# A change to a kernel

A Trainium2 kernel in Tile. Each change is traced through the code before it is run; then its result is given, and at the end why.

## The inputs

The reference program's inputs, by name, type and shape:

~~~text
x: float32 [8, 512, 32, 32]
L0_conv_Wq: float32 [512, 512]
L0_conv_bq: float32 [512]
L0_conv_Wk: float32 [512, 512]
L0_conv_bk: float32 [512]
L0_conv_Wv: float32 [512, 512]
L0_conv_bv: float32 [512]
L0_conv_Wp: float32 [512, 512]
L0_conv_bp: float32 [512]
L1_conv_g_w: float32 [256, 512]
L1_conv_g_b: float32 [256]
L1_conv_theta_w: float32 [256, 512]
L1_conv_theta_b: float32 [256]
L1_conv_phi_w: float32 [256, 512]
L1_conv_phi_b: float32 [256]
L1_conv_W_w: float32 [512, 256]
L1_conv_W_b: float32 [512]
L1_conv_gamma: float32 [512]
L1_conv_beta: float32 [512]
~~~

## The kernel

This version passes the check below. Parts that the changes do not touch are left out, as marked.

~~~python
from contextlib import ExitStack
import concourse.bass as bass
import concourse.tile as tile
from concourse import mybir
from concourse.masks import make_identity
from concourse._compat import with_exitstack
F32 = mybir.dt.float32
I32 = mybir.dt.int32
AF = mybir.ActivationFunctionType
ALU = mybir.AluOpType
AX = mybir.AxisListType
PSUM = bass.MemoryType.PSUM
DRAM = bass.MemoryType.DRAM
P = 128
HEADS = 8
# ... lines 16 to 22 left out
def unshifted(ctx: ExitStack, tc: tile.TileContext, a: dict, out: bass.AP):
    nc = tc.nc
    B, C, H, W = a["x"].shape
    N = H * W
    CC = C // P
    NB = N // P
    NH = N // 512
    D = C // HEADS
    SCALE = float(D) ** -0.5
    NPAIR = HEADS // 2
    CI = a["WgT"].shape[1]
    IC = CI // P
    LATE = 3
    WARM = 8
    LAG = 2
    const = ctx.enter_context(tc.tile_pool(name="const", bufs=1))
    small = ctx.enter_context(tc.tile_pool(name="small", bufs=4))
    xp = ctx.enter_context(tc.tile_pool(name="xp", bufs=2))
    mats = ctx.enter_context(tc.tile_pool(name="mats", bufs=1))
# ... lines 42 to 48 stand in the diff
    dram2 = ctx.enter_context(tc.tile_pool(name="dram2", bufs=2, space=DRAM))
    x_v = a["x"].rearrange("b (cc p) h w -> b p cc (h w)", p=P)
    out_v = out.rearrange("b (cc p) h w -> b p cc (h w)", p=P)
    def pe(ins):
        tc.keep_in_program_order(ins)
    dve = sp = pe
    free = ["s0", "s1", "s2", "s3"]
    def bank(tag, name):
        return psum.tile([P, 2, 512], F32, tag=tag, name=name)
    def next_bank(name):
        free.append(free.pop(0))
# ... lines 60 to 62 left out
    def load_x(b):
        t = xp.tile([P, CC, N], F32, tag="x", name=f"x_{b}")
# ... lines 65 to 67 left out
    def load_col(name, dma):
        t = const.tile(list(a[name].shape), F32, tag=name, name=name)
        dma.dma_start(t, a[name])
        return t
    turned = {n: a[n].rearrange("(c p) f -> p c f", p=P) for n in ("WqT", "WvT", "WkT", "WpT", "WgT")}
    theta, phi = (a[n].rearrange("(c p) f -> p c f", p=P) for n in ("WthetaT", "WphiT"))
    kept, corner = {}, {}
    def quarter(name, m, k):
        ks = slice(k * CC // 2, (k + 1) * CC // 2)
        if name == "tp":
            return (theta, phi)[m][:, ks, :]
        half = turned[name].shape[2] // 2
        return turned[name][:, ks, m * half:(m + 1) * half]
    def weight_sums(w, a21):
        for to, l, r, op in ((3, a21, w[:, 2], ALU.add), (4, w[:, 3], w[:, 0], ALU.subtract),
                             (5, w[:, 0], a21, ALU.subtract), (6, w[:, 1], w[:, 4], ALU.subtract)):
            nc.vector.tensor_tensor(w[:, to], l, r, op)
    queue = ["WqT", "WkT", "WvT"]
# ... lines 86 to 93 stand in the diff
        rest[name] = t[:, 14 * half:]
        return t, t[:, :14 * half].rearrange("p (i k f) -> p i k f", i=7, k=2)
    def load_w(dma):
        if not queue:
            return
        name = queue.pop(0)
        half = quarter(name, 0, 0).shape[2]
        t, w = weights_tile(name, half)
        loaded.append((name, w))
        if name in kept:
            of = kept["plain"] if name == "WpT" and len(queue) == 2 else kept[name]
            ins = dma.dma_start(t[:, :of.shape[1]], of)
# ... lines 106 to 109 left out
        for to, m, k in ((w[:, 0], 0, 0), (w[:, 1], 0, 1), (w[:, 2], 1, 1), (corner[name], 1, 0)):
            dma.dma_start(to, quarter(name, m, k))
    def weights(name, sums_done=False):
        n, w = loaded.pop(0)
        assert n == name
        if name not in kept:
            if not sums_done:
                weight_sums(w, corner[name])
            if name not in ("WqT", "WkT"):
                keep("plain" if name == "WpT" else name, w)
        return w
    def keep(name, w):
# ... lines 122 to 132 stand in the diff
                nc.vector.tensor_tensor(to, l, r, op)
        kept[name] = dram.tile([P, WIDTH], F32, tag=f"kept_{name}", name=f"kept_{name}")
        nc.sync.dma_start(kept[name][:, :14 * w.shape[3]], w.rearrange("p i k f -> p (i k f)"))
        nc.sync.dma_start(kept[name][:, 14 * w.shape[3]:], rest[name])
    def join_bias(w):
        t = block("wp_bv")
        half = C // 2
        for m, quarters in enumerate(((w[:, 0], w[:, 1]), (corner["WpT"], w[:, 2]))):
            to, one = (t[:, i, m * half:(m + 1) * half] for i in range(2))
            for c in range(CC):
                nc.gpsimd.tensor_scalar(one if c else to, quarters[c // 2][:, c % 2, :], bv[:, c:c + 1], 1.0,
                                        ALU.mult, ALU.mult)
                if c:
                    nc.gpsimd.tensor_tensor(to, to, one, ALU.add)
        ps = next_bank("pbp")[:, 0, :CC]
        for oc in range(CC):
            pe(nc.tensor.matmul(ps[:, oc:oc + 1], t[:, 0, oc * P:(oc + 1) * P], ones, start=True, stop=True,
                                skip_group_check=True))
        nc.vector.tensor_tensor(bp, bp, ps, ALU.add)
    def data_sums(quarters, name, which=(1, 2, 3, 4), **how):
        data = dict(zip(("11", "12", "21", "22"), quarters), name=name)
        more_sums(data, which, **how)
        return data
    def more_sums(data, which, pin=lambda ins: None):
        for i in which:
            l, r = {1: ("12", "11"), 2: ("22", "t1"), 3: ("22", "12"), 4: ("21", "t2")}[i]
            data[f"t{i}"] = block(f"t{i}_{data['name']}")
            pin(nc.vector.tensor_tensor(data[f"t{i}"], data[l], data[r], ALU.subtract))
    def inner_sums(data, which, pin=lambda ins: None):
        d, name = data[which], f"{which}_{data['name']}"
        b11, b12, b21, b22 = (d[:, k, h * 256:(h + 1) * 256] for k in range(2) for h in range(2))
        t = block(f"i_{name}").rearrange("p a (b n) -> p (a b) n", b=2)
        pin(nc.vector.tensor_tensor(t[:, 0], b12, b11, ALU.subtract))
        pin(nc.vector.tensor_tensor(t[:, 1], b22, t[:, 0], ALU.subtract))
        pin(nc.vector.tensor_tensor(t[:, 2], b22, b12, ALU.subtract))
        pin(nc.vector.tensor_tensor(t[:, 3], b21, t[:, 1], ALU.subtract))
        data[f"inner {which}"] = {"11": b11, "21": b21, "22": b22, **{f"t{i + 1}": t[:, i] for i in range(4)}}
    def quarters_of(t):
        return [t[:, k * CC // 2:(k + 1) * CC // 2, h * 512:(h + 1) * 512] for k in range(2) for h in range(NH)]
    SEVEN = (("11", 0, "11", 0, (("11", True),)), ("s1t1", 3, "t1", 1, (("22", True),)),
             ("s2t2", 4, "t2", 0, (("12", True),)), ("s4", 6, "22", 1, (("12", False),)),
             ("s3t3", 5, "t3", 0, (("22", False),)), ("12", 1, "21", 2, (("11", False),)),
             ("t4", 2, "t4", 0, (("21", True),)))
# ... lines 176 to 189 stand in the diff
                    c = rows(q).start + int(to[0]) - 1
                    at = cols(q).start + (int(to[1]) - 1) * 256
                    (first if is_first and begins else add)((slice(c, c + 1), slice(at, at + 256)), ps)
                yield
    def seven(name, w, data, positions_out, first, add, between=None, early=False,
              by_chunk=False, inner=None):
        nk, half = w.shape[2], w.shape[3]
# ... lines 197 to 207 stand in the diff
            ps, d = slots[s], data[di]
            if positions_out:
                parts = [(ps.rearrange("p h (i f) -> p (h i) f", f=half)[:, i, :], i * half // 512,
                          lambda k, i=i: d[:, k, i * P:(i + 1) * P], lambda k: w[:, wi, k, :])
                         for i in range(512 // P)]
            else:
                parts = [(ps[:, m, :], m, lambda k, m=m: w[:, wi, k, m * P:(m + 1) * P], lambda k: d[:, k, :])
                         for m in range(half // P)]
            work = [(*part, k) for part in parts for k in range(nk)]
            if by_chunk and n == 0:
                work.sort(key=lambda one: one[4])
            for to_ps, at, lhsT, rhs, k in work:
# ... lines 220 to 228 stand in the diff
    def rows(q):
        return q[0] if isinstance(q[0], slice) else slice((int(q[0]) - 1) * CC // 2, int(q[0]) * CC // 2)
    def cols(q):
        return q[1] if isinstance(q[1], slice) else slice((int(q[1]) - 1) * 512, int(q[1]) * 512)
    def add_to(t, pin=lambda ins: None):
        def add(q, ps):
            at = t[:, rows(q), cols(q)]
            pin(nc.vector.tensor_tensor(at, at, ps if len(ps.shape) == 3 else ps.unsqueeze(1), ALU.add))
        return add
    xt = xp.tile([P, CC, N], F32, tag="x", name="x_0")
    heads = const.tile([P, P], F32, tag="heads", name="heads")
    nc.vector.memset(heads, 0.0)
    _, w_first = weights_tile("WqT", C // 2)
    loaded.append((queue.pop(0), w_first))
    corner["WqT"] = block("a21_WqT")[:, :, :C // 2]
    for x_part, w_part in (((0, 1, 0), (w_first[:, 0], 0, 0, 0, 1)), ((1, 2, 0), (w_first[:, 0], 0, 0, 1, 2)),
                           ((2, 4, 0), (w_first[:, 1], 0, 1, 0, 2)), ((0, 2, 1), (w_first[:, 2], 1, 1, 0, 2)),
                           ((2, 4, 1), (corner["WqT"], 1, 0, 0, 2))):
        c0, c1, h = x_part
        at = slice(h * 512, (h + 1) * 512)
        nc.sync.dma_start(xt[:, c0:c1, at], x_v[0, :, c0:c1, at])
        to, m, k, c0, c1 = w_part
        nc.scalar.dma_start(to[:, c0:c1], quarter("WqT", m, k)[:, c0:c1])
    ps = next_bank("warm_ps")[:, 0, :]
    for i in range(WARM):
        pe(nc.tensor.matmul(ps[:, :P], heads, heads, start=True, stop=True))
    bq, bk = load_col("bq", nc.scalar), load_col("bk", nc.scalar)
# ... lines 256 to 260 left out
    stats = const.tile([P, CC, B * NH, 6], F32, tag="stats", name="stats")
    folds = const.tile([P, D], F32, tag="folds", name="folds")
    nc.vector.memset(folds, 0.0)
    for i in range(4):
        nc.vector.memset(folds[i * P // 4:(i + 1) * P // 4, i * D // 4:(i + 1) * D // 4], 1.0)
    folds8 = const.tile([P, D], F32, tag="folds8", name="folds8")
    nc.gpsimd.memset(folds8, 0.0)
    nc.gpsimd.affine_select(out=folds8, in_=folds8, compare_op=ALU.is_gt, fill=1.0, base=1 - P // 8,
                            pattern=[[-P // 8, 8], [0, D // 8]], channel_multiplier=1)
    nc.gpsimd.affine_select(out=folds8, in_=folds8, compare_op=ALU.is_ge, fill=0.0, base=0,
                            pattern=[[-P // 8, 8], [0, D // 8]], channel_multiplier=1)
    for j in range(2):
        nc.vector.memset(heads[j * D:(j + 1) * D, j * D:(j + 1) * D], 1.0)
    mv = const.tile([P, CC, 2], F32, tag="mv", name="mv")
    gates = const.tile([P, B * NPAIR], F32, tag="gates", name="gates")
    ngamma = const.tile([P, CC], F32, tag="ngamma", name="ngamma")
    spill = [dram.tile([P, CC, N], F32, tag=f"spill{b}", name=f"spill{b}") for b in range(B - LATE + 1)]
    spill_g = {b: dram.tile([P, IC * N + IC * C], F32, tag=f"spillg{b}", name=f"spillg{b}")
               for b in range(B - LATE, B - 1)}
    def halves(t):
        return t.rearrange("p (h n) -> p h n", h=NH)
    def heads_of(b, what, w, bias, data, pin=lambda ins: None, later=None, **how):
        t = mats.tile([P, CC, N], F32, tag=what, name=f"{what}_{b}")
        peak = small.tile([P, CC], F32, tag=f"peak_{what}", name=f"peak_{what}_{b}")
        def first(q, ps):
            if isinstance(q[0], slice):
                c = q[0].start
                nc.scalar.activation(t[:, c, q[1]], ps, AF.Identity, bias=bias[:, c:c + 1])
                return
            for m in range(2):
                c = rows(q).start + m
                if how.get("early") and q == "21":
                    nc.vector.tensor_scalar(t[:, c, cols(q)], ps[:, m, :], bias[:, c:c + 1], 1.0, ALU.add, ALU.mult)
                else:
                    nc.scalar.activation(t[:, c, cols(q)], ps[:, m, :], AF.Identity, bias=bias[:, c:c + 1])
        seven(f"p{what}_{b}", w, data, False, first, add_to(t, pin), **how)
        def peaks():
            for c in range(CC):
                ins = nc.vector.tensor_reduce(peak[:, c:c + 1], t[:, c, :], AX.X, ALU.max, apply_absolute_value=True)
                if b == 0:
                    dve(ins)
        if later is None:
            peaks()
        else:
            later.append(peaks)
        return t, peak
    def values(b, w, data, between=None):
        v = mats.tile([P, NB, C], F32, tag="v", name=f"v_{b}")
        def at(q):
# ... lines 310 to 312 left out
        seven(f"pv_{b}", w, data, True, lambda q, ps: nc.scalar.copy(at(q), as_v(ps)),
              lambda q, ps: dve(nc.vector.tensor_tensor(at(q), at(q), as_v(ps), ALU.add)), between)
        return v
    def bound_scores(b, q, k, peak_q, peak_k):
        nc.vector.tensor_tensor(peak_q, peak_q, peak_k, ALU.mult)
        ps = next_bank(f"bound_{b}")[:, 0, :]
        pe(nc.tensor.matmul(ps[:, :CC], heads, peak_q, start=True, stop=True))
        gate = gates[:, b * NPAIR:(b + 1) * NPAIR]
        nc.vector.tensor_scalar(gate, ps[:, :CC], BOUND / SCALE, 1.0, ALU.is_le, ALU.mult)
        for p in range(NPAIR):
            nc.gpsimd.tensor_scalar(q[:, p, :], q[:, p, :], gate[:, p:p + 1], 1.0, ALU.mult, ALU.mult)
    def columns(ps, lhsT, rhs):
        for j in range(2):
            pe(nc.tensor.matmul(ps[j * D:(j + 1) * D, :], lhsT, rhs(j), start=True, stop=True, skip_group_check=True))
    def attention(b, q, k, v, near_end, make_f=None):
        units = [(p, h) for p in range(NPAIR) for h in range(NH)]
        steps = [(u, m) for u in range(len(units)) for m in range(NB)]
        es, accs, sums, folded, o = {}, {}, {}, {}, {}
        rows = {}
        tags = list(free)
        def part(u):
            p, h = units[u]
            return o["o"][:, p, h * 512:(h + 1) * 512]
        def scores(i):
            u, m = steps[i]
            p, h = units[u]
            ps = bank(tags[(0, 1, 3)[i] if i < 3 else (i + 1) % 2], f"ps_{b}_{u}_{m}")
            for j in range(2):
                r = slice(j * D, (j + 1) * D)
                for c in range(2):
                    keys = slice(m * P + c * P // 2, m * P + (c + 1) * P // 2)
                    pe(nc.tensor.matmul(ps[c * P // 2:(c + 1) * P // 2, j, :], k[r, p, keys],
                                        q[r, p, h * 512:(h + 1) * 512], start=True, stop=True, skip_group_check=True))
            e = block(f"e_{b}_{u}_{m}")
            nc.scalar.activation(e, ps, AF.Exp, scale=SCALE)
            es[u, m] = e
            if m == 1:
                accs[u] = w3.tile([P, 2, 512], F32, tag="acc", name=f"acc_{b}_{u}")
                nc.vector.tensor_tensor(accs[u], es[u, 0], e, ALU.add)
            elif m > 1:
                ins = nc.vector.tensor_tensor(accs[u], accs[u], e, ALU.add)
                if i == len(steps) - 1 and not make_f:
                    dve(ins)
            if m == NB - 1 and u == len(units) - 1 and make_f:
# ... lines 357 to 359 left out
        def weighted(i):
            u, m = steps[i]
            p, _ = units[u]
            if m == 0:
                sums[u] = bank(tags[2 + u % 2], f"po_{b}_{u}")
            ps, e = sums[u], es.pop((u, m))
            for r in range(2):
                keys = slice(r * P // 2, (r + 1) * P // 2)
                for j in range(2):
                    pe(nc.tensor.matmul(ps[j * D:(j + 1) * D, r, :], v[keys, m, (2 * p + j) * D:(2 * p + j + 1) * D],
                                        e[keys, j, :], start=(m == 0), stop=(m == NB - 1), skip_group_check=True))
            if m == NB - 1:
                if not o:
                    o["o"] = mats.tile([P, CC, N], F32, tag="o", name=f"o_{b}")
                nc.scalar.copy(part(u), ps[:, 0, :])
                ins = nc.vector.tensor_tensor(part(u), part(u), ps[:, 1, :], ALU.add)
                if i == len(steps) - 1 and not make_f:
                    dve(ins)
        def together(to, parts):
            nc.sync.dma_start(to, parts[0])
            for part_of in parts[1:]:
# ... lines 381 to 417 stand in the diff
            d = dram2.tile([16, 512], F32, tag="den", name=f"den_d_{b}")
            nc.sync.dma_start(d, ri.rearrange("(a s) n -> a s n", a=16)[:, 0, :])
# ... lines 420 to 431 stand in the diff
            return d.rearrange("(j i) n -> j (i n)", j=2)
        def rows_of(g, d):
            if "all" not in rows:
                rows["all"] = foldp.tile([P, 8, 512], F32, tag="fold", name=f"r_{b}")
            rows[g] = rows["all"][:, 4 * g:4 * g + 4, :].rearrange("q i n -> q (i n)")
            for j in range(2):
                sp(nc.sync.dma_start(rows[g][j * D:(j + 1) * D, :], d[j].partition_broadcast(D)))
        def normalize(d):
            for g in range(2):
                if g not in rows:
                    rows_of(g, d[g])
            r = rows["all"]
            def products():
                for g in range(2):
                    for h in range(NH):
                        at = o["o"][:, 2 * g:2 * g + 2, h * 512:(h + 1) * 512]
                        dve(nc.vector.tensor_tensor(at, at, r[:, 4 * g + h:4 * g + 4:2, :], ALU.mult))
            return products
        for i in range(len(steps) + LAG):
            if i < len(steps):
                scores(i)
            if make_f and i == 2:
                make_f(bank(tags[2], f"pf_{b - 1}"))
            if i in ((len(steps) - 5, len(steps) - 3) if make_f else (len(steps) - 2,)):
# ... lines 456 to 458 left out
            if make_f and i == 46:
                first_den = denominators(0, bank(tags[2], f"den_{b}_0")[:, 0, :])
        free[:] = tags
        if make_f:
            return o["o"], lambda ps: denominators(1, ps), lambda d: normalize((first_den, d))
        return o["o"], all_denominators, normalize
    def project(b, xt, o, w, between, data=None):
        def first(q, ps):
            if isinstance(q[0], slice):
                ps = ps.unsqueeze(1)
            for m in range(ps.shape[1]):
                c = rows(q).start + m
                at = xt[:, c, cols(q)]
                ins = nc.vector.scalar_tensor_tensor(at, ps[:, m, :], bp[:, c:c + 1], at, ALU.add, ALU.add)
                if b == B - 1 and q == "11":
                    dve(ins)
        seven(f"pp_{b}", w, data or data_sums(quarters_of(o), f"o_{b}"), False, first, add_to(xt), between,
              early=b == B - 1, inner="WpT" if 0 < b < B - 1 else None)
    def theta_phi(b, w, data, between):
        tp = mats.tile([P, NB, 2 * CI], F32, tag="o", name=f"tp_{b}")
        def at(q):
            return tp[:, (int(q[1]) - 1) * NB // 2:int(q[1]) * NB // 2, (int(q[0]) - 1) * CI:int(q[0]) * CI]
        def as_tp(ps):
            return ps.rearrange("p h (i f) -> p (h i) f", f=CI)
        def first(q, ps):
            ins = nc.vector.tensor_tensor(at(q), as_tp(ps), tpb[:, int(q[0]) - 1].to_broadcast([P, NB // 2, CI]),
                                          ALU.add)
            if q == "11":
                dve(ins)
        seven(f"ptp_{b}", w, data, True, first,
              lambda q, ps: nc.vector.tensor_tensor(at(q), at(q), as_tp(ps), ALU.add),
              {0: lambda: "t3" in data or more_sums(data, (3, 4), pin=dve), **between})
        return tp
    def make_f(b, tp, ps):
        f = rest["WgT"][:, :IC * CI].rearrange("p (c d) -> p c d", c=IC)
        ps = ps[:, 0, :].rearrange("p (c d) -> p c d", c=IC)
        for c in range(IC):
            for i in range(NB):
                pe(nc.tensor.matmul(ps[:, c, :], tp[:, i, c * P:(c + 1) * P], tp[:, i, CI:],
# ... lines 498 to 500 left out
    def nonlocal_(b, xt, data, f, wg, before_wf, between=None):
        ww = block(f"ww_{b}")
        nc.sync.dma_start(ww, a["WwT"].rearrange("(c p) f -> p c f", p=P))
        g = [w3.tile([P, N], F32, tag="acc", name=f"g_{b}_{d}") for d in range(IC)]
# ... lines 505 to 509 left out
        def first(q, ps):
            d = int(q[0]) - 1
            if between and q == "21":
                nc.vector.tensor_scalar(part(q), ps[:, 0, :], gb[:, d:d + 1], 1.0, ALU.add, ALU.mult)
            else:
                nc.scalar.activation(part(q), ps[:, 0, :], AF.Identity, bias=gb[:, d:d + 1])
        seven(f"pg_{b}", wg, data, False, first,
              lambda q, ps: nc.vector.tensor_tensor(part(q), part(q), ps[:, 0, :], ALU.add),
              between or {5: f_meanwhile}, early=bool(between))
# ... lines 519 to 521 left out
        for d in range(IC):
            ps = next_bank(f"pwf_{b}_{d}")[:, 0, :]
# ... lines 524 to 526 left out
        if b >= B - LATE:
            late[b] = xt, g, wf
            return
        half = C // 2
# ... lines 531 to 535 left out
        b11, b12, b21, b22 = (g[k][:, h * 512:(h + 1) * 512] for k in range(2) for h in range(NH))
        for to, l, r in ((t[0], b12, b11), (t[1], b22, t[0]), (t[2], b22, b12), (t[3], b21, t[1])):
            nc.vector.tensor_tensor(to, l, r, ALU.subtract)
        for to, l, r, op in ((3, wf[:, 0, half:], w[2], ALU.add), (4, w[3], w[0], ALU.subtract),
                             (5, w[0], wf[:, 0, half:], ALU.subtract), (6, w[1], w[4], ALU.subtract)):
            nc.vector.tensor_tensor(w[to], l, r, op)
        class Blocks:
            shape = (P, 7, 1, half)
            def __getitem__(self, at):
                _, i, k, m = at
                return w[i][:, m]
        def first_z(q, ps):
            for m in range(2):
                c = rows(q).start + m
                at = xt[:, c, cols(q)]
                nc.vector.scalar_tensor_tensor(at, ps[:, m, :], wb[:, c:c + 1], at, ALU.add, ALU.add)
        data = {"11": b11, "21": b21, "22": b22, "t1": t[0], "t2": t[1], "t3": t[2], "t4": t[3]}
        data = {n: d.rearrange("p (k n) -> p k n", k=1) for n, d in data.items()}
        seven(f"pz_{b}", Blocks(), data, False, first_z, add_to(xt))
        for oc in range(CC):
            for h in range(NH):
                nc.vector.bn_stats(stats[:, oc, b * NH + h, :], xt[:, oc, h * 512:(h + 1) * 512])
            nc.sync.dma_start(spill[b][:, oc, :], xt[:, oc, :])
    late, z = {}, {}
    def put_away(b):
        xt, g, wf = late[b]
        spill_dma = sp if b == B - 2 else lambda ins: None
        for d in range(IC):
            spill_dma(nc.sync.dma_start(spill_g[b][:, d * N:(d + 1) * N], g[d]))
        spill_dma(nc.sync.dma_start(spill_g[b][:, IC * N:], wf))
    def take_back(b):
        t = wr.tile([P, IC * N + IC * C], F32, tag="w", name=f"gwf_{b}")
        nc.sync.dma_start(t, spill_g[b])
        late[b] = (late[b][0], [t[:, d * N:(d + 1) * N] for d in range(IC)],
                   t[:, IC * N:].rearrange("p (d c) -> p d c", d=IC))
    def reload(b, pool, tag):
        t = pool.tile([P, CC, N], F32, tag=tag, name=f"z_{b}")
        for cc in range(CC):
            sp(nc.sync.dma_start(t[:, cc, :], spill[b][:, cc, :]))
        z[b] = [t[:, cc, :] for cc in range(CC)]
    def reload_chunks(b):
        z[b] = []
        for cc in range(CC):
# ... lines 579 to 585 stand in the diff
        for d in range(IC):
            for h in range(h0, h1):
                pe(nc.tensor.matmul(ps[:, h - h0, :], wf[:, d, oc * P:(oc + 1) * P], g[d][:, h * 512:(h + 1) * 512],
                                    start=(d == 0), stop=(d == IC - 1), skip_group_check=True))
        def sums():
# ... lines 591 to 610 stand in the diff
        nc.scalar.activation(std, mv[:, oc, 1:2], AF.Sqrt, bias=eps)
        dve(nc.vector.tensor_tensor(shift, mv[:, oc, 0:1], ngamma[:, oc:oc + 1], ALU.mult))
        return std, shift
    def finish(oc, gs, shift):
        dve(nc.vector.reciprocal(gs, gs))
        dve(nc.vector.scalar_tensor_tensor(shift, shift, gs, beta[:, oc:oc + 1], ALU.mult, ALU.add))
# ... lines 617 to 627 stand in the diff
    for to, l, r, op in ((t[0], b12, b11, ALU.subtract), (w[:, 3], a21, w[:, 2], ALU.add),
                         (w[:, 4], w[:, 3], w[:, 0], ALU.subtract), (t[1], b22, t[0], ALU.subtract),
                         (w[:, 6], w[:, 1], w[:, 4], ALU.subtract), (t[2], b22, b12, ALU.subtract),
                         (w[:, 5], w[:, 0], a21, ALU.subtract), (t[3], b21, t[1], ALU.subtract)):
        dve(nc.vector.tensor_tensor(to, l, r, op))
    data = {"11": b11, "21": b21, "22": b22, "t1": t[0], "t2": t[1], "t3": t[2], "t4": t[3]}
    q, peak_q = heads_of(0, "q", weights("WqT", True), bq, data, early=True, by_chunk=True)
    keep_inner("WqT", w_first)
    load_w(nc.sync)
    bv, bp, gb, wb, gamma, beta = (load_col(n, nc.sync) for n in ("bvc", "bp", "gb", "Wb", "gamma", "beta"))
    nc.vector.tensor_scalar(ngamma, gamma, -1.0, 1.0, ALU.mult, ALU.mult)
# ... lines 639 to 641 left out
    w = weights("WkT")
    k, peak_k = heads_of(0, "k", w, bk, data)
    keep_inner("WkT", w)
    load_w(nc.sync)
    v = values(0, weights("WvT"), data, {3: lambda: bound_scores(0, q, k, peak_q, peak_k)})
    load_w(nc.sync)
    held = {}
    for b in range(B):
        last = b == B - 1
        nxt = {}
        if not last:
            nxt["x"] = load_x(b + 1)
# ... lines 654 to 659 stand in the diff
                more_sums(nxt["data"], (2,))
            else:
                more_sums(nxt["data"], (3, 4), dve)
        def held_f(ps):
            held["f"] = make_f(b - 1, held["tp"], ps)
        o, denominators, normalize = attention(b, q, k, v, near_end, held_f if last else None)
        between = None
        if not last:
            inner_sums(nxt["data"], "21", dve)
            more_sums(nxt["data"], (3, 4), dve)
            later = []
            q, peak_q = heads_of(b + 1, "q", weights("WqT"), bq, nxt["data"], dve, inner="WqT",
                                 later=later,
                                 between={1: lambda: inner_sums(nxt["data"], "t4", dve)})
            load_w(nc.sync)
            def norm():
                nxt["products"] = normalize(denominators(next_bank(f"den_{b}")[:, 0, :]))
            v = values(b + 1, weights("WvT"), nxt["data"], {1: norm, 2: later[0], 5: lambda: nxt["products"]()})
            load_w(nc.sync)
            def sums_of_o():
# ... lines 680 to 686 stand in the diff
        else:
# ... lines 688 to 694 stand in the diff
            for i, tag in enumerate("vqk"):
                reload(i, mats, tag)
            reload(3, foldp, "fold")
        w = weights("WpT")
        if b == 0:
            join_bias(w)
        project(b, xt, o, w, between, nxt.get("o"))
        if b == 0:
            keep_inner("WpT", w)
        load_w(nc.sync)
        if b == B - LATE:
            for cc in range(CC):
                nc.sync.dma_start(spill[b][:, cc, :], xt[:, cc, :])
        data = data_sums(quarters_of(xt), f"x1_{b}", (1, 2, 3, 4) if last else (1, 2))
        if last:
# ... lines 710 to 722 stand in the diff
            held.update(x=xt, tp=tp)
        else:
            nonlocal_(b, xt, data, lambda ps: make_f(b, tp, ps), weights("WgT"), before_wf)
            load_w(nc.sync)
            if b in spill_g:
                put_away(b)
        xt = nxt.get("x")
    last_z()
    good = const.tile([P, 1], F32, tag="good", name="good")
    nc.vector.tensor_reduce(good, gates, AX.X, ALU.min)
    ps = next_bank("count")[:, 0, :]
# ... lines 734 to 739 left out
def shifted(ctx: ExitStack, tc: tile.TileContext, a: dict, out: bass.AP):
    nc = tc.nc
    B, C, H, W = a["x"].shape
    N = H * W
    CC, NB, NH, D = C // P, N // P, N // 512, C // HEADS
    CI = a["WgT"].shape[1]
    IC = CI // P
    const = ctx.enter_context(tc.tile_pool(name="gconst", bufs=1))
    work = ctx.enter_context(tc.tile_pool(name="gwork", bufs=1))
    two = ctx.enter_context(tc.tile_pool(name="gtwo", bufs=2))
    ps2 = ctx.enter_context(tc.tile_pool(name="gps2", bufs=2, space=PSUM))
    ps1 = ctx.enter_context(tc.tile_pool(name="gps1", bufs=2, space=PSUM))
    dram = ctx.enter_context(tc.tile_pool(name="gdram", bufs=1, space=DRAM))
    x_v = a["x"].rearrange("b (cc p) h w -> b p cc (h w)", p=P)
    out_v = out.rearrange("b (cc p) h w -> b p cc (h w)", p=P)
    def load_w(name):
        k, m = a[name].shape
# ... lines 757 to 759 left out
    def load_col(name):
        t = const.tile(list(a[name].shape), F32, tag=name, name=f"g_{name}")
        nc.sync.dma_start(t, a[name])
        return t
    def load_row(name):
        t = const.tile([P, a[name].shape[0]], F32, tag=name, name=f"g_{name}")
        nc.sync.dma_start(t, a[name].partition_broadcast(P))
        return t
    wq, wk, wv, wp, wth, wph, wg, ww = (
        load_w(n) for n in ("WqT", "WkT", "WvT", "WpT", "WthetaT", "WphiT", "WgT", "WwT"))
    bq, bk, bp, gb, wb, gamma, beta = (load_col(n) for n in ("bq", "bk", "bp", "gb", "Wb", "gamma", "beta"))
# ... lines 771 to 775 left out
    stats_d = dram.tile([B, P, CC, NH, 6], F32, tag="stats", name="g_stats")
    def mm(n, pairs, name):
        ps = ps1.tile([P, 512], F32, tag="mm", name=name)
        for i, (l, r) in enumerate(pairs):
            nc.tensor.matmul(ps[:, :n], l, r, start=(i == 0), stop=(i == len(pairs) - 1))
        return ps[:, :n]
    def image(b):
        xt = work.tile([P, CC, N], F32, tag="x", name="g_x")
        nc.sync.dma_start(xt, x_v[bass.ds(b, 1)].rearrange("b p cc n -> p (b cc) n"))
        v = work.tile([P, NB, C], F32, tag="v", name="g_v")
        o = work.tile([P, CC, N], F32, tag="o", name="g_o")
        for i in range(NB):
            ps = mm(C, [(xt[:, c, i * P:(i + 1) * P], wv[:, c, :]) for c in range(CC)], "g_pv")
            nc.vector.tensor_tensor(v[:, i, :], ps, bv, ALU.add)
# ... lines 790 to 824 left out
        for oc in range(CC):
# ... lines 826 to 832 left out
        for t, w, bias in ((th, wth, thb), (ph, wph, phb)):
# ... lines 834 to 851 left out
        for oc in range(CC):
# ... lines 853 to 872 left out
    gs = const.tile([P, CC], F32, tag="gs", name="g_gs")
    nc.vector.tensor_tensor(gs, rstd, gamma, ALU.mult)
    with tc.For_i(0, B, 1) as b:
        t = work.tile([P, CC, N], F32, tag="x", name="g_z")
        at = out_v[bass.ds(b, 1)].rearrange("b p cc n -> p (b cc) n")
# ... lines 878 to 883 left out
def kernel(**inputs):
# ... lines 885 to 891 left out
    def columns(v):
        return np.ascontiguousarray(np.asarray(v).reshape(-1, P).T)
# ... lines 894 to 926 left out
~~~

## The check

Each version is built for the chip and then run in the instruction-level simulator with its race detector on. The run must end, and the outputs must be finite and agree with the reference within bounds. A version can fail by a data race, a semaphore race, a deadlock, NaN or inf, wrong values, a read of memory that it has not written, or a refusal by the build. The simulator fills memory that was never written with NaN and refuses most reads of bytes that still belong to an earlier tile. Tile gives a tile its slot at its first write; tiles of one tag take their slots in the order in which the code first writes them, while other ready work may be reordered; a deadlock over slots is found when the kernel is built.

## Change 1, to the kernel above

~~~diff
--- before.py
+++ after.py
@@ -42,7 +42,6 @@
     wr = ctx.enter_context(tc.tile_pool(name="wr", bufs=2))
     w3 = ctx.enter_context(tc.tile_pool(name="w3", bufs=3))
     foldp = ctx.enter_context(tc.tile_pool(name="foldp", bufs=1))
-    fold1 = ctx.enter_context(tc.tile_pool(name="fold1", bufs=1))
     ring = ctx.enter_context(tc.tile_pool(name="ring", bufs=10))
     psum = ctx.enter_context(tc.tile_pool(name="psum", bufs=1, space=PSUM))
     dram = ctx.enter_context(tc.tile_pool(name="dram", bufs=1, space=DRAM))
@@ -86,8 +85,8 @@
     for b in range(B):
         queue += (["WqT", "WvT", "WkT"] if b < B - 1 else []) + ["WpT", "tp", "WgT"]
     loaded = []
-    INNER = (1, 2)
-    WIDTH = 7 * C + len(INNER) * 3 * P
+    INNER = {"WqT": (1, 6, 2), "WkT": (1, 6, 2), "WpT": (1, 2)}
+    WIDTH = 7 * C + 3 * 3 * P
     rest = {}
     def weights_tile(name, half):
         t = wr.tile([P, WIDTH], F32, tag="w", name=f"w_{name}")
@@ -122,11 +121,11 @@
         kept[name] = dram.tile([P, 14 * w.shape[3]], F32, tag=f"kept_{name}", name=f"kept_{name}")
         nc.sync.dma_start(kept[name], w.rearrange("p i k f -> p (i k f)"))
     def inner_blocks(w, name, n):
-        a = w[:, INNER[n]]
+        a = w[:, INNER[name][n]]
         extra = rest[name][:, n * 3 * P:(n + 1) * 3 * P].rearrange("p (i f) -> p i f", i=3)
         return [a[:, 0, :P], a[:, 1, :P], a[:, 1, P:], a[:, 0, P:], extra[:, 0], extra[:, 1], extra[:, 2]]
     def keep_inner(name, w):
-        for n in range(len(INNER)):
+        for n in range(len(INNER[name])):
             a11, a12, a22, a21, s2, s3, s4 = inner_blocks(w, name, n)
             for to, l, r, op in ((s3, a11, a21, ALU.subtract), (a21, a21, a22, ALU.add), (s2, a21, a11, ALU.subtract),
                                  (s4, a12, s2, ALU.subtract)):
@@ -176,14 +175,18 @@
     EARLY = (SEVEN[0], SEVEN[5], *SEVEN[1:4], ("s3t3", 5, "t3", 0, (("22", False), ("21", True))),
              ("t4", 2, "t4", 2, (("21", False),)))
     FIVE = (SEVEN[0], SEVEN[1], SEVEN[2], SEVEN[3], ("s3t3", 5, "t3", 0, (("22", False), ("21", False))))
+    FOUR = (SEVEN[0], ("s1t1", 3, "t1", 1, (("22", True), ("12", True))), ("s2t2", 4, "t2", 0, (("12", False),)),
+            FIVE[4])
+    STEPS = {2: [0] * 4 + [1] * 14, 3: [0, 0, 1, 1, 0, 1, 1, 2, 2, 2, 2, 2, 2, 2, 2, 1]}
     def nested(name, stage, w, data, tags, first, add):
         slots = [bank(tag, f"{name}_in_{tag}") for tag in tags]
-        for n, (q, di, begins) in enumerate((("11", "21", False), ("21", "t4", True))):
+        goes_to = {1: ("11", "21", False), 6: ("12", "22", False), 2: ("21", "t4", True)}
+        for n, (q, di, begins) in enumerate(goes_to[i] for i in INNER[stage]):
             a, d = inner_blocks(w, stage, n), data[f"inner {di}"]
-            pair = slots if n == 0 else slots[::-1]
+            pair = slots[::-1] if n % 2 else slots
             begun = set()
             for _, wi, di, s, reads in SEVEN:
-                ps = pair[s % 2 if s < 2 else 1][:, s // 2, n * 256:(n + 1) * 256]
+                ps = pair[s % 2 if s < 2 else 1][:, s // 2, n % 2 * 256:(n % 2 + 1) * 256]
                 pe(nc.tensor.matmul(ps, a[wi], d[di], start=s not in begun, stop=True, skip_group_check=True))
                 begun.add(s)
                 for to, is_first in reads:
@@ -197,11 +200,16 @@
         tags = list(free)
         free[:] = [tags[3], tags[1], tags[0], tags[2]] if early else [tags[3], tags[1], tags[2], tags[0]]
         slots, begun = {}, set()
-        steps = iter(())
+        steps, three = iter(()), inner and len(INNER[inner]) == 3
+        counts = iter(STEPS[len(INNER[inner])] if inner else ())
         if inner:
             free[:] = [tags[1], tags[2], tags[3], tags[0]]
             steps = nested(name, inner, w, data, tags[2:], first, add)
-        for n, (what, wi, di, s, reads) in enumerate(FIVE if inner else EARLY if early else SEVEN):
+        def read(reads, ps, m):
+            for to, is_first in reads:
+                c = rows(to).start + m
+                (first if is_first else add)((slice(c, c + 1), cols(to)), ps[:, m, :])
+        for n, (what, wi, di, s, reads) in enumerate(FOUR if three else FIVE if inner else EARLY if early else SEVEN):
             if s not in slots or early and what == "t4":
                 slots[s] = bank(tags[s], f"{name}_{s}_{n}")
                 begun -= {one for one in begun if one[0] == s}
@@ -220,9 +228,11 @@
                 pe(nc.tensor.matmul(to_ps, lhsT(k), rhs(k), start=(s, at) not in begun, stop=(k == nk - 1),
                                     skip_group_check=True))
                 begun.add((s, at))
-                if n:
-                    next(steps, None)
-            for to, is_first in reads:
+                if three and k == nk - 1:
+                    read(reads, ps, at)
+                for _ in range(next(counts, 0)):
+                    next(steps)
+            for to, is_first in () if three else reads:
                 (first if is_first else add)(to, ps)
             if between and n in between:
                 between[n]()
@@ -381,37 +391,25 @@
                 nc.gpsimd.dma_start(to, part_of, accum_op=ALU.add)
         def spread(u, pin=lambda ins: None, meanwhile=lambda: None):
             g, i = divmod(u, 4)
-            if not make_f:
-                acc = accs.pop(u).rearrange("p j n -> p (j n)")
-                if u == 0:
-                    folded["t"] = foldp.tile([P, 4, 1024], F32, tag="fold", name=f"fold_{b}")
-                t = folded["t"]
-                together(t[i * P // 4:(i + 1) * P // 4, g, :],
-                         [acc[k * P // 4:(k + 1) * P // 4, :] for k in range(4)])
-                if i == 3:
-                    two = t[:, g, :].rearrange("(r s) n -> s r n", s=2)
-                    together(t[g * D:(g + 1) * D, 2, :], [two[0], two[1]])
-                if u == len(units) - 1:
-                    folded["all"] = t[:, 2, :]
+            acc = accs.pop(u).rearrange("p j n -> p (j n)")
+            if u == 0:
+                folded["t"] = foldp.tile([P, 4, 1024], F32, tag="fold", name=f"fold_{b}")
+            t = folded["t"]
+            to = t[i * P // 4:(i + 1) * P // 4]
+            parts = [acc[k * P // 4:(k + 1) * P // 4, :] for k in range(4)]
+            if make_f and u == len(units) - 1:
+                for k in range(4):
+                    (nc.scalar if k % 2 else nc.sync).dma_start(to[:, (k + 1) % 4, :], parts[k])
+                meanwhile()
+                for l, r in ((1, 2), (3, 0), (1, 3)):
+                    pin(nc.vector.tensor_tensor(to[:, l], to[:, l], to[:, r], ALU.add))
                 return
-            if i == 0:
-                folded[g] = foldp.tile([P, 4, 1024], F32, tag="fold", name=f"fold_{b}_{g}")
-            acc = accs.pop(u).rearrange("p j n -> p (j n)")
-            for k in range(4):
-                eng = nc.scalar if make_f and u == len(units) - 1 and k % 2 else nc.sync
-                eng.dma_start(folded[g][i * P // 4:(i + 1) * P // 4, k, :], acc[k * P // 4:(k + 1) * P // 4, :])
-            if i == 3:
-                t = folded[g]
-                meanwhile()
-                if g == 0:
-                    folded[g] = fold1.tile([P, 1, 1024], F32, tag="fold1", name=f"fold1_{b}")
-                for part_of in fold_parts(g, t, pin):
-                    part_of()
-        def fold_parts(g, t, pin):
-            return [lambda to=to, l=l, r=r: pin(nc.vector.tensor_tensor(to, l, r, ALU.add)) for to, l, r in (
-                (t[:, 0], t[:, 0], t[:, 1]), (t[:, 2], t[:, 2], t[:, 3]), (folded[g][:, 0], t[:, 0], t[:, 2]))]
+            together(to[:, g, :], parts)
+            if i == 3 and not make_f:
+                two = t[:, g, :].rearrange("(r s) n -> s r n", s=2)
+                together(t[g * D:(g + 1) * D, 2, :], [two[0], two[1]])
         def all_denominators(ps):
-            t = folded.pop("all")
+            t = folded.pop("t")[:, 2, :]
             columns(ps, folds8, lambda j: t[:, j * 512:(j + 1) * 512])
             ri = t[:, :512]
             nc.vector.reciprocal(ri, ps)
@@ -420,12 +418,11 @@
             d = d.rearrange("(j g i) n -> g j (i n)", j=2, g=2)
             return d[0], d[1]
         def denominators(g, ps):
-            t = folded.pop(g)
-            columns(ps, folds, lambda j: t[:, 0, j * 512:(j + 1) * 512])
-            alone = make_f and g == 1
-            ri = (fold1.tile([P, 1, 1024], F32, tag="fold1", name=f"ri_{b}") if alone else t)[:, 0, :512]
+            t = folded["t"][:, g, :]
+            columns(ps, folds, lambda j: t[:, j * 512:(j + 1) * 512])
+            ri = (w3.tile([P, N], F32, tag="acc", name=f"ri_{b}") if g else t)[:, :512]
             nc.vector.reciprocal(ri, ps)
-            if alone:
+            if g:
                 rows_of(0, first_den)
             d = dram2.tile([8, 512], F32, tag=f"den{g}", name=f"den_d_{b}_{g}")
             nc.sync.dma_start(d, ri.rearrange("(a s) n -> a s n", a=8)[:, 0, :])
@@ -579,7 +576,7 @@
             t = block(f"z_{b}_{cc}").rearrange("p h n -> p (h n)")
             nc.sync.dma_start(t, spill[b][:, cc, :])
             z[b].append(t)
-    def late_unit(b, oc, h0=0, h1=NH, meanwhile=lambda: None):
+    def late_unit(b, oc, h0=0, h1=NH, sums_now=True):
         _, g, wf = late[b]
         t = z[b][oc]
         ps = next_bank(f"pz_{b}_{oc}_{h0}")[:, :h1 - h0, :]
@@ -591,20 +588,18 @@
             at = t[:, h0 * 512:h1 * 512]
             dve(nc.vector.scalar_tensor_tensor(at, ps.rearrange("p h n -> p (h n)"), wb[:, oc:oc + 1], at,
                                                ALU.add, ALU.add))
-            meanwhile()
             for h in range(h0, h1):
                 dve(nc.vector.bn_stats(stats[:, oc, b * NH + h, :], t[:, h * 512:(h + 1) * 512]))
-        return sums
+        if not sums_now:
+            return sums
+        sums()
     def last_z():
         order = [B - LATE, B - 1, *range(B - LATE + 1, B - 1)]
-        begun = None
         for oc in range(CC):
-            for n, b in enumerate(order[:-1] if oc == 0 else order):
+            for n, b in enumerate(order if oc else [B - 1]):
                 for h0, h1 in ((0, 1), (1, 2)) if (oc, n) == (CC - 1, LATE - 1) else ((0, NH),):
-                    finish_one = n == 0 and begun
-                    late_unit(b, oc, h0, h1, (lambda: finish(oc - 1, *begun)) if finish_one else lambda: None)()
-            begun = begin(oc)
-        finish(CC - 1, *begun)
+                    late_unit(b, oc, h0, h1)
+            finish(oc, *begin(oc))
     def begin(oc):
         dve(nc.vector.bn_aggr(mv[:, oc, :], stats[:, oc, :, :].rearrange("p s k -> p (s k)")))
         std, shift = (small.tile([P, 1], F32, tag=n, name=f"{n}_{oc}") for n in ("gs", "shift"))
@@ -617,11 +612,12 @@
         dve(nc.vector.tensor_tensor(gs, gs, gamma[:, oc:oc + 1], ALU.mult))
         for i, b in enumerate(sorted(z)):
             t = z[b][oc]
-            if i == 0 or oc == CC - 1 and i % 2 == 0:
-                dve(nc.vector.tensor_scalar(t, t, gs, shift, ALU.mult, ALU.add))
-            else:
-                nc.scalar.activation(t, t, AF.Identity, bias=shift, scale=gs)
-            nc.sync.dma_start(out_v[b, :, oc, :], t)
+            for at in (slice(0, 512), slice(512, N)) if i == 0 and oc < CC - 1 else (slice(0, N),):
+                if oc == CC - 1 and i % 2 == 0:
+                    dve(nc.vector.tensor_scalar(t[:, at], t[:, at], gs, shift, ALU.mult, ALU.add))
+                else:
+                    nc.scalar.activation(t[:, at], t[:, at], AF.Identity, bias=shift, scale=gs)
+                nc.sync.dma_start(out_v[b, :, oc, at], t[:, at])
     b11, b12, b21, b22 = quarters_of(xt)
     t = [block(f"t{i}_x_0") for i in range(4)]
     w, a21 = w_first, corner["WqT"]
@@ -654,6 +650,7 @@
         def near_end():
             if not last:
                 nxt["data"] = data_sums(quarters_of(nxt["x"]), f"x_{b + 1}", (1, 2))
+                inner_sums(nxt["data"], "22")
             elif "data" not in nxt:
                 nxt["data"] = data_sums(quarters_of(held["x"]), f"x1_{b - 1}_again", (1,))
             elif "t2" not in nxt["data"]:
@@ -680,7 +677,9 @@
                 nxt["o"] = data_sums(quarters_of(o), f"o_{b}")
                 if b:
                     inner_sums(nxt["o"], "21")
-            k, peak_k = heads_of(b + 1, "k", weights("WkT"), bk, nxt["data"], inner="WkT", between={2: sums_of_o})
+            later_k = []
+            k, peak_k = heads_of(b + 1, "k", weights("WkT"), bk, nxt["data"], later=later_k, inner="WkT",
+                                 between={1: sums_of_o})
             if b:
                 inner_sums(nxt["o"], "t4")
             load_w(nc.sync)
@@ -688,7 +687,7 @@
             nonlocal_(b - 1, held["x"], nxt["data"], held["f"], weights("WgT"), lambda: None,
                       {3: lambda: nxt.update(d=denominators(next_bank(f"den_{b}_1")[:, 0, :]))})
             z[b - 1] = [held["x"][:, cc, :] for cc in range(CC)]
-            between = {4: late_unit(b - 1, 0)}
+            between = {4: late_unit(b - 1, 0, sums_now=False)}
             normalize(nxt["d"])()
             load_w(nc.sync)
             put_away(b - 1)
@@ -710,13 +709,15 @@
             reload_chunks(B - LATE)
         elif b > B - LATE and b != B - 2:
             z[b] = [xt[:, cc, :] for cc in range(CC)]
-        tp = theta_phi(b, weights("tp"), data, {} if last else {3: lambda: bound_scores(b + 1, q, k, peak_q, peak_k)})
+        tp = theta_phi(b, weights("tp"), data, {} if last else
+                       {1: later_k[0], 3: lambda: bound_scores(b + 1, q, k, peak_q, peak_k)})
         load_w(nc.sync)
         def before_wf():
             if last:
+                late_unit(B - LATE, 0)
                 z[b] = [xt[:, cc, :] for cc in range(CC)]
+                reload(4, mats, "o")
                 take_back(B - LATE + 1)
-                reload(4, mats, "o")
         if last:
             take_back(B - LATE)
         if b == B - 2:
~~~

### Trace

1. Hunks in order.
 - Pool `fold1` goes.
 - `INNER` becomes a dict, three blocks for WqT/WkT and two for WpT. `WIDTH` becomes 7*C + 9*P.
 - `inner_blocks`/`keep_inner` index by name.
 - `FOUR`, `STEPS`, `goes_to` are new, and `nested` alternates bank pairs by n % 2.
 - `seven` paces nested steps with `counts` and reads per chunk through `read`.
 - `spread`/`denominators` use one `fold` tile, and `ri` moves to tag `acc`.
 - `late_unit`, `last_z`, `finish` and `before_wf` are reordered.
 - `inner_sums(.., "22")` and `later_k` are new.

2. Space. `w` has two slots and grows by 384 fp32 each: 2 * 1536 = 3072 B. `fold1` gave back 4096 B. The net sum shrinks.

3. Algebra of the third block. `SEVEN` holds `("s4", 6, "22", 1, (("12", False),))`, and `goes_to[6]` is `("12", "22", False)`, which agrees. Blocks 1 and 2 agree with their `SEVEN` entries too. `keep_inner` overwrites a21 of block 6 in place. `FOUR` uses only blocks 0, 3, 4, 5, so nobody later reads block 6 plain. `data["inner 22"]` is made in `near_end`, before both consumers. This place closes.

4. Count of nested steps. Three blocks times seven products are 21. `STEPS[3]` has 16 entries summing to 0+0+1+1+0+1+1+8*2+1 = 21. `FOUR` issues 4 products * 2 chunks * 2 k = 16 matmuls. `STEPS[2]` sums to 14 over 18 entries, and `FIVE` issues 20 matmuls. `next(steps)` therefore never raises StopIteration.

5. Order of first writes against adds for the three-block case, matmul index i from 0. Nexts done after each i: i=2:1, 3:2, 4:2, 5:3, 6:4, 7:6, 8:8, 9:10, 10:12, 11:14, 12:16, 13:18, 14:20, 15:21.
 - "11": chunk 0 is written at i=1 and chunk 1 at i=3, each before that matmul's nexts. Nested items 0 and 1 follow, adding to rows 0 and 1. Good.
 - "12": `s1t1` does `first` at i=5 and i=7. Nested items 7 and up, which add to "12", start at i=8. Good.
 - "21": its first writes come only from nested n=2, items 14 to 20: item 14 gives inner "11", item 15 inner "22", item 16 inner "12" (`s2t2`, True), and inner "21" comes with the final `t4`, item 20.

6. Question: does `s3t3` add into "21" before those firsts? Its reads are `("22", False), ("21", False)`, at i=13 (chunk 0) and i=15 (chunk 1). `if three and k == nk - 1: read(...)` stands before `next(steps)`. At i=13, 16 nexts are done, items 0 to 15. The add at i=13 covers `t[:, 2, 0:512]`. Columns 0:256 were written by item 14, but columns 256:512 are written only by item 16, which runs after this add.
 So `nc.vector.tensor_tensor(at, at, ps...)` reads bytes of the new `q_1` tile that nothing has written under that name. Item 16 then overwrites them with `first`, so the `s3t3` term would be lost as well.

7. Chunk 1 at i=15: 20 nexts are done (items 0 to 19). Inner "21" (row 3, columns 0:256) begins at item 20, the one next left for i=15 after the read. The add again touches an unwritten quarter. Both adds stand in the code as issued, and Tile keeps dependencies in that order, so no reordering cures them.

8. Next place, `WIDTH`. For `WpT`, `keep_inner` loops n over 2 and writes `extra` columns 0:768 of `rest["WpT"]`. `rest[name] = t[:, 14 * half:]` now has 4736 - 3584 = 1152 columns. The unchanged line `nc.sync.dma_start(kept[name][:, 14 * w.shape[3]:], rest[name])` copies all 1152. Who writes columns 768:1152 of that tile? The first load of WpT writes only quarters `w[:, 0]`, `w[:, 1]`, `w[:, 2]` and the corner block. `weight_sums` fills 3 to 6, and `weights_tile` has no memset. Nobody does. The slot (second of two: WqT, WkT, WvT, WpT) still holds bytes of the WkT tile there. With the old constant the width was 768 and fully written; for WqT and WkT, n=2 fills it. This is an independent fault of the same kind.

9. Nested banks. n=0 and n=2 share columns 0:256 and n=1 takes 256:512 with the pair swapped. By the Trainium skill's PSUM page, a starting matmul clears the written-bits of the whole bank on the quadrants it writes. Each n issues its products after the previous n's groups have finished accumulating, so no open sum loses its bits across n. The VectorE reads of n=0 precede n=2's rewrite in the code, and Tile tracks that reuse. Closed.

10. Folding on the last image. u=7 sends four parts to `to[:, (k + 1) % 4, :]` of partitions 96:128, so section 0 is overwritten. `denominators(0)` at i == 46 read section 0 earlier in the code, so this is a tracked reuse. The adds (1,2), (3,0), (1,3) leave the total in section 1, which `denominators(1)` reads. All operands start at partition 96, one quadrant. `ri` takes a third `acc` slot beside the two `g` tiles. Its wait on `acc_7_7` ends with the four DMAs.

11. Tail. `late_unit(B - LATE, 0)` in `before_wf` follows `take_back(B - LATE)` and `reload_chunks`. The late images' stats for oc 0 come from image B-2 in `project`, B-LATE here, and B-1 in `last_z`. `finish` splits an output in two disjoint halves. The deciding line for where `before_wf` is called is left out. Nothing printed forms a cycle.

12. Ranking. Steps 6 and 7 occur in the first `heads_of(1, "q", ...)` with `inner="WqT"`, while step 8 comes later in image 0. All are certain on every schedule, and all are reads of bytes not written under their tile. The forecast is a refused read of unwritten or stale memory.

Verdict before the run: it reads memory that it has not written, or goes out of bounds (chance of passing: 4 in 100).

### Result

The version read memory that it had not written, or went out of bounds.

~~~text
RuntimeError: Attempt to read data for sbuf tensor q_1_1254 (id: 123) accessed memory that's potentially conflicting with
  - q_0_162 (line 293, id: 26)
~~~

## Trying a fix

Step 6 found this: the refused read is of `q_1_1254` (id 123), while `q_0_162` (line 293, id 26) is the earlier tile whose bytes it meets. Nested "21" must make its first writes before `s3t3` adds to them; order (1, 2, 6) supplies that. Step 8's unwritten WpT columns are mended too.

~~~diff
--- before.py
+++ after.py
@@ -86,5 +86,5 @@
         queue += (["WqT", "WvT", "WkT"] if b < B - 1 else []) + ["WpT", "tp", "WgT"]
     loaded = []
-    INNER = {"WqT": (1, 6, 2), "WkT": (1, 6, 2), "WpT": (1, 2)}
+    INNER = {"WqT": (1, 2, 6), "WkT": (1, 2, 6), "WpT": (1, 2)}
     WIDTH = 7 * C + 3 * 3 * P
     rest = {}
@@ -131,7 +131,8 @@
                                  (s4, a12, s2, ALU.subtract)):
                 nc.vector.tensor_tensor(to, l, r, op)
-        kept[name] = dram.tile([P, WIDTH], F32, tag=f"kept_{name}", name=f"kept_{name}")
+        extras = len(INNER[name]) * 3 * P
+        kept[name] = dram.tile([P, 14 * w.shape[3] + extras], F32, tag=f"kept_{name}", name=f"kept_{name}")
         nc.sync.dma_start(kept[name][:, :14 * w.shape[3]], w.rearrange("p i k f -> p (i k f)"))
-        nc.sync.dma_start(kept[name][:, 14 * w.shape[3]:], rest[name])
+        nc.sync.dma_start(kept[name][:, 14 * w.shape[3]:], rest[name][:, :extras])
     def join_bias(w):
         t = block("wp_bv")
~~~

Items 7 to 13 now write "21" from i=8 to i=11, before the adds at i=13 and i=15. `inner t4` exists after i=7, and "12" is written by then for items 14 to 20. WpT keeps 4352 written columns. SBUF and PSUM sizes stay the same. The new risk is ring pressure, since `inner 22` lives longer, and a hidden fault in the tail, whose left-out lines cannot be traced. Passing is the likelier outcome. Chance of passing: 82 in 100.

The patched version passed the check.

The run confirms that both reads of unwritten bytes are gone in simulation; the patched version was not run on a chip. The patch cures the fault: the nested items have written every part of "21" by i=11, before either `s3t3` add. It gives up the slack before `inner t4`, which the `q` call makes after i=7 and now reads at i=8. The `extras` hunk was not tested alone, so its need is not proven by a run.

## Why change 1 failed

The deciding rule is the check's: the simulator refuses most reads of bytes that still belong to an earlier tile, here the read of `at` by the `tensor_tensor` add. `mats` has one slot per tag, so a new `q` takes over the old bytes. Before the change, `FIVE` read after the whole product, when all 14 nested items were out. A chip would be harmed by the code's own order (not run): the later `first` overwrites the sum and drops the `s3t3` term there.

The trace in hindsight. The forecast was right, by the right cause. Steps 5 to 7 decided it, and their counts hold. Step 8 is partly false: "The slot (second of two: WqT, WkT, WvT, WpT) still holds bytes of the WkT tile there". The queue loads WqT, WkT, WvT, WqT, WvT, WkT, WpT, so WpT is the seventh `w` tile and follows the second WvT tile in a two-slot pool. Its finding stands: 1152 columns are copied and 768 written. The failing run stopped before reaching it, and the patched version limits the copy with `extras`. Step 11 leaned partly on left-out lines.

To carry over. When a product's reads are split per chunk and interleaved with a paced generator that makes the first writes of the same tile, count the generator items released before each accumulating read, and compare them with the item that first writes each part of its range.
